# A change to a kernel

A Trainium2 kernel in raw Bass. Each change is traced through the code before it is run; then its result is given, and at the end why.

## The inputs

From the reference program:

~~~python
kernel_name = 'mk_prb_d1_jaxref_r8_0bf9f9'
~~~

The reference program's inputs, by name, type and shape:

~~~text
L0_attn_hidden_states: float32 [2, 1024, 512]
L0_attn_W_in: float32 [2048, 512]
L0_attn_conv_w: float32 [1024, 4]
L0_attn_conv_b: float32 [1024]
L0_attn_Wx: float32 [64, 1024]
L0_attn_dt_ln_w: float32 [32]
L0_attn_b_ln_w: float32 [16]
L0_attn_c_ln_w: float32 [16]
L0_attn_Wdt: float32 [1024, 32]
L0_attn_dt_bias: float32 [1024]
L0_attn_A: float32 [1024, 16]
L0_attn_D_param: float32 [1024]
L0_attn_W_out: float32 [512, 1024]
L0_ffn_qweight_gu: uint32 [64, 2752]
L0_ffn_qzeros_gu: uint32 [4, 344]
L0_ffn_scales_gu: float32 [4, 2752]
L0_ffn_g_idx_gu: int32 [512]
L0_ffn_qweight_down: uint32 [172, 512]
L0_ffn_qzeros_down: uint32 [10, 64]
L0_ffn_scales_down: float32 [10, 512]
L0_ffn_g_idx_down: int32 [1376]
~~~

## The kernel

This version passes the check below. Parts that the changes do not touch are left out, as marked.

~~~python
from contextlib import ExitStack
import concourse.bass as bass
from concourse import mybir
ALU = mybir.AluOpType
ACT = mybir.ActivationFunctionType
F32 = mybir.dt.float32
F32R = mybir.dt.float32r
U32 = mybir.dt.uint32
I32 = mybir.dt.int32
P = 128
T = 512
HID = 512
KT = HID // P
D = 1024
NC = D // P
N = 16
R = 32
XP = R + 2 * N
TAPS = 4
HALO = TAPS - 1
F = 1376
NF = -(-F // P)
GROUP = 128
G_GU = HID // GROUP
G_D = F // GROUP
EPS_LN = 1e-5
EPS_RMS = 1e-6
PAIR = 2
SPC = N // PAIR
STEPS = NC * SPC
FIRST = 0
NA, NBR = 3, 3
NDA, NHB = 6, 3
NGATE = 4
NCV = 3
HEAD = 8
EXP_LEAD = 2
POOL_LAG = 3
SUM_LAG = 3
G_STEP = [-6, 0] + [10 + (25 * j) // 8 for j in range(NF - 2)]
UP_STEP = [s + 1 for s in G_STEP]
DOWN_STEP = [8, 12] + [s + 5 for s in G_STEP[2:]]
HIGH_STEP = [-3, 10] + [s + 2 for s in UP_STEP[2:]]
GATE_STEP = [-9, -7, -4, 4, 11, 20, 27, 37]
EARLY = -10
DTZ_STEP = [13 * q - 4 for q in range(1, NC // 2)]
ROWS_STEP = 60
LOAD_X_STEP = 10
LN_STEP = 30
XT_STEP = [38, 38, 39, 39]
U_STEP = [41 + (10 * c) // 7 for c in range(NC)]
WX_STEP = [s + 5 for s in U_STEP]
MS_STEP = 57
DTZ0_STEP = 59
WOUT_STEP = [SPC * (c + 1) + 6 for c in range(NC - 1)] + [6]
PREADD = [s % 4 != 3 for s in range(STEPS)]
DA_SLOT = [s % NDA for s in range(STEPS)]
HB_SLOT = [s % NHB for s in range(STEPS - 1)] + [1]
def since(slots, s):
    return next(d for d in range(1, STEPS) if slots[s - d] == slots[s])
def at(steps, s):
    return [n for n, x in enumerate(steps) if x == s]
def width(j):
    return min(P, F - j * P)
def block_items(s):
    return ([("g", j) for j in at(G_STEP, s)] + [("up", j) for j in at(UP_STEP, s)]
            + [("gate", c) for c in at(GATE_STEP, s)])
def items(s):
    order = block_items(s)
    for k in (0, 1):
        order += [("dtz", 2 * q + 2 + k) for q in at(DTZ_STEP, s - k)]
    order += [("down", j) for j in at(DOWN_STEP, s)]
    order += [("xt", t) for t in at(XT_STEP, s)]
    order += [("u", c) for c in at(U_STEP, s)]
    if s == MS_STEP:
        order.append(("ms", 0))
    if s == DTZ0_STEP:
        order += [("dtz", 0), ("dtz", 1)]
    order += [("wout", c) for c in at(WOUT_STEP, s)]
    if s - STEPS >= EARLY:
        order += block_items(s - STEPS)
    return order
ITERATION = [*range(HEAD, STEPS), *range(HEAD)]
ALL_ITEMS = [x for s in ITERATION for x in items(s)]
AHEAD = {x for s in range(EARLY, HEAD) for x in block_items(s)} | {("wout", NC - 1)}
E_ORDER = [x for s in range(EARLY, STEPS) for x in block_items(s) if x[0] != "up"]
PSUM_ORDER = [x for x in ALL_ITEMS if x[0] not in ("down", "wout")]
RING_A = [x for x in ALL_ITEMS if x[0] in ("gate", "u", "wout")]
RING_B = [x for x in ALL_ITEMS if x[0] in ("g", "up", "down")]
PSUM_PRE = PSUM_ORDER.index(("xt", 0))
A_PRE, B_PRE = RING_A.index(("u", 0)), RING_B.index(("g", 0))
FOR_NEXT = {x for x in ALL_ITEMS if x[0] == "u" or x in AHEAD and x[0] != "wout"}
UNIT = {("u", c): c for c in range(NC)}
UNIT |= {("gate", c): NC + c for c in range(NC)}
UNIT |= {("wout", c): 2 * NC + c for c in range(NC)}
UNIT |= {("g", j): 3 * NC + 2 * j for j in range(NF)}
UNIT |= {("up", j): 3 * NC + 2 * j + 1 for j in range(NF)}
UNIT |= {("down", j): 3 * NC + 2 * NF + j for j in range(NF)}
UNITS = len(UNIT)
KIND = {n: kind for kind, n in UNIT.items()}
VEC_LINKS = 110
ACT_LINKS = 4
def build(nc, x, W_in, conv_w, conv_b, Wx, dt_ln_w, b_ln_w, c_ln_w, Wdt, dt_bias, A, D_param, W_out,
          qw_gu, qz_gu, sc_gu, idx_gu, qw_d, qz_d, sc_d, idx_d, consts, out):
    tokens = x.shape[0] * x.shape[1]
    BLOCKS = tokens // T
    PER_SEQ = x.shape[1] // T
    LAST = BLOCKS - 1
    assert LAST > 0
    assert len(RING_A) % NA == 0 and len(RING_B) % NBR == 0 and len(set(ALL_ITEMS)) == len(ALL_ITEMS)
    x_tok = x.rearrange("b (k t p) h -> (b k) t p h", p=P, t=T // P)
    out_tok = out.rearrange("b (k t p) h -> (b k) t p h", p=P, t=T // P)
    ctx = ExitStack()
    with ctx:
        def sb(name, shape, dt=F32):
            return ctx.enter_context(nc.sbuf_tensor(name, shape, dt))
        def sem(name):
            return ctx.enter_context(nc.semaphore(name))
        units = nc.dram_tensor("weight_units", [UNITS, P, 2 * T], F32, kind="Internal").ap()
        bc_dram = nc.dram_tensor("bc_rows", [2 * N, T], F32, kind="Internal").ap()
# ... lines 121 to 135 left out
        y_hl = sb("y_hl", [P, 2, T], F32R)
        u_raw = sb("u_raw", [P, NCV, T + HALO])
        conv = sb("conv", [P, NCV, T])
        e_cg = sb("e_cg", [P, T])
        sp_l = sb("sp_l", [P, 2, T])
        delta = sb("delta", [P, 4, T])
# ... lines 142 to 167 left out
        ps = ctx.enter_context(nc.psum_tensor("ps", [P, 8, T], F32))
        acc = ps[:, 0:4, :]
        PB = [ps[:, 4, :], ps[:, 5, :]]
        Y = ps[:, 6, :]
        M = ps[:, 7, :]
# ... lines 173 to 184 left out
        p_full = sem("p_full"); p_read = [sem("p_read0"), sem("p_read1")]
        exp_done = sem("exp_done"); dbu_done = sem("dbu_done"); scan_done = sem("scan_done")
        p_done = sem("p_done"); pair_added = sem("pair_added"); nsum_done = sem("nsum_done")
        bb_full = [sem(f"bb_full{g}") for g in range(SPC)]
        cb_full = [sem(f"cb_full{g}") for g in range(SPC)]
        bc_stored = sem("bc_stored")
        sp_ready = sem("sp_ready"); delta_ready = sem("delta_ready"); du_ready = sem("du_ready")
        ud_ready = sem("ud_ready"); y_added = sem("y_added"); y_gated = sem("y_gated")
        yh_ready = sem("yh_ready"); yl_ready = sem("yl_ready"); wout_done = sem("wout_done")
        gate_ready = sem("gate_ready")
        h_ready = sem("h_ready"); hh_ready = sem("hh_ready"); hl_ready = sem("hl_ready")
        down_done = sem("down_done")
        ln_full = sem("ln_full"); ln_var = sem("ln_var"); ln_pow = sem("ln_pow")
        ln_stats = sem("ln_stats"); ln_norm = sem("ln_norm")
        xh_ready = sem("xh_ready"); xt_ready = sem("xt_ready")
        cv_ready = sem("cv_ready"); ue_ready = sem("ue_ready"); u_ready = sem("u_ready")
        sq_ready = sem("sq_ready"); xdn_ready = sem("xdn_ready")
        rows_full = sem("rows_full"); rows_added = sem("rows_added"); rows_left = sem("rows_left")
        vec_link = sem("vec_link"); act_link = sem("act_link")
        def step_no(i, s):
            return STEPS * i + (STEPS + s + 1)
        def chunk_no(i, c):
            return NC * i + (NC + c + 1)
        def added_no(i, s):
            return sum(PREADD) * i + sum(PREADD[k] if k >= 0 else 0 for k in range(s + 1)) if s >= 0 else (
                sum(PREADD) * i - sum(PREADD[k] for k in range(STEPS + s + 1, STEPS)))
        def limit(base, m):
            return cst[:, base:base + 1] if m is FIRST else cst[:, bass.ds(m + base, 1)]
        def wait(eng, semaphore, count):
            if not (isinstance(count, int) and count <= 0):
                eng.wait_ge(semaphore, count)
        def iteration(i, kind):
            back = kind in AHEAD
            return (0, -1) if i is None else (i, -back)
        def psum_at(i, shift, kind):
            pos = PSUM_ORDER.index(kind)
            bank, size = pos % 2, len(PSUM_ORDER)
            per = len(range(bank, size, 2))
            prologue = len([k for k in range(PSUM_PRE, size) if k % 2 == bank])
            return (bank, size * i + (size * shift + size - PSUM_PRE + pos + 1),
                    per * i + (per * shift + prologue + pos // 2 + 1))
        def psum_use(i, kind):
            return psum_at(*iteration(i, kind), kind)
        def psum_free(eng, i, kind):
            bank, _, nth = psum_use(i, kind)
            wait(eng, p_read[bank], nth - 1)
        def fill(ring, pre, slots, i, shift, kind):
            pos = ring.index(kind)
            per = len(ring) // slots
            prologue = len([k for k in range(pre, len(ring)) if k % slots == pos % slots])
            left_out = (len([k for k in range(pos % slots, pos, slots) if ring[k] in FOR_NEXT])
                        if isinstance(i, int) and i + shift == LAST else 0)
            return pos % slots, per * i + (per * shift + prologue + pos // slots + 1 - left_out)
        def unit_slot(eng, i, kind):
            if kind in RING_A:
                slot, times = fill(RING_A, A_PRE, NA, *iteration(i, kind), kind)
                eng.wait_ge(a_full[slot], 16 * times)
                return ring_a, slot
            slot, times = fill(RING_B, B_PRE, NBR, *iteration(i, kind), kind)
            eng.wait_ge(b_full[slot], 16 * times)
            return ring_b, slot
        WORDS = 2 * F * KT
# ... lines 247 to 261 left out
        LOW = 32
# ... lines 263 to 271 left out
        STAGES = len(stage)
        w_int, w_deq = [ud[:, 0, :], ud[:, 1, :]], [sp_l[:, 0, :], sp_l[:, 1, :]]
        ZEROED = 10
        lnx = [conv[:, 0, :], conv[:, 1, :], conv[:, 2, :], e_cg[:]]
        DEQ = 3 * NC
        def unit_view(tile, n):
            kind, k = KIND[n]
            if kind in ("g", "up") and width(k) < P:
                return tile.rearrange("p a (k f) -> p a k f", k=KT)[:, :, :, 0:width(k)]
            if kind == "down":
                return tile[0:width(k)]
            return tile
        def unit_dram(n):
            return unit_view(units[n].rearrange("p (a t) -> p a t", a=2), n)
        def unit_used(sp, i, shift, kind):
            if kind[0] == "down":
                wait(sp, down_done, NF * i + (NF * shift + kind[1] + 1))
            elif kind == ("wout", NC - 1):
                wait(sp, wout_done, chunk_no(i, NC * shift + NC - 1))
            elif kind[0] == "wout":
                wait(sp, wout_done, chunk_no(i, NC * shift + kind[1]))
            else:
                wait(sp, p_full, psum_at(i, shift, kind)[1])
        def load_down_words(sp):
            full = F // P
            for r in range(8):
                for tile, lo, hi in ((dword_tiles[0], 0, NC), (dword_tiles[1], NC, full)):
                    sp.dma_start(tile[r:P:8, 0:hi - lo, :].bitcast(U32),
                                 qw_d[P // 8 * lo:P // 8 * hi, :].rearrange("(j w) f -> w j f", w=P // 8)
                                 ).then_inc(dwords_full, 16)
                sp.dma_start(dwords[full][r:F - full * P:8, :], qw_d[P // 8 * full:, :]).then_inc(dwords_full, 16)
        def out_project(pe, into_acc, i, c):
            _, slot = unit_slot(pe, i, ("wout", c % NC))
            pe.wait_ge(yl_ready, chunk_no(i, c))
            into_acc(ring_a, slot, P, y_hl, wout_done, last_of_block=c == -1)
        block = ctx.enter_context(nc.Block())
        @block.sync
        def _(sp):
            def load_x(m, block_no):
                for t in range(KT):
                    sp.dma_start(lnx[t], x_tok[block_no, t]).then_inc(ln_full, 16)
# ... lines 313 to 333 left out
            def load(i, shift, kind):
# ... lines 335 to 340 left out
                if shift and ring[before][0] == "wout" and before >= pre:
                    sp.wait_ge(full[pos % slots], 16 * fill(ring, pre, slots, 0, -1, ring[before])[1])
                elif not (shift and before < pre):
                    unit_used(sp, i, shift - (before < 0), ring[before])
# ... lines 345 to 349 left out
            for kind in RING_A[-NA:]:
                if kind[0] == "wout":
                    slot, times = fill(RING_A, A_PRE, NA, 0, -1, kind)
                    sp.wait_ge(a_full[slot], 16 * times)
            def iteration_loads(i, final=False):
                for s in ITERATION:
                    if s == ROWS_STEP:
                        if final:
                            sp.wait_ge(rows_left, 16 * KT * i + 16)
                        else:
                            sp.wait_ge(u_ready, NC * i + 2 * NC)
                        for t in range(KT):
                            sp.dma_start(lnx[t], x_tok[i, t]).then_inc(rows_full, 16)
# ... lines 363 to 372 left out
        def _(pe):
            def parts3(psum, stat, mov, start, stop):
                for k, (a, b) in enumerate(((0, 0), (0, 1), (1, 0))):
                    last = nc.tensor.matmul(psum, stat(a), mov(b), start=start and k == 0, stop=stop and k == 2,
                                            skip_group_check=True)
                return last
# ... lines 379 to 424 left out
            def project(i, kind, bank, w):
                ring, slot = unit_slot(pe, i, kind)
                psum_free(pe, i, kind)
                for f in range(KT):
                    last = parts3(PB[bank][0:w, :], lambda a: ring[:, slot, a, f * P:f * P + w],
                                  lambda b: xT[:, b, f, :], f == 0, f == KT - 1)
                last.then_inc(p_full, 1)
            def into_acc(ring, slot, rows, hl, done, first=False, last_of_block=False):
                for t in range(KT):
                    last = parts3(acc[:, t, :], lambda a: hl[0:rows, a, t * P:(t + 1) * P],
                                  lambda b: ring[0:rows, slot, b, :], first, last_of_block)
                last.then_inc(done, 1)
            def transposes(i, t):
                kind = ("xt", t)
                bank, _, _ = psum_use(i, kind)
                psum_free(pe, i, kind)
                for f in range(KT):
                    last = nc.tensor.transpose(PB[bank][:, f * P:(f + 1) * P], lnx[t][:, f * P:(f + 1) * P], ident)
                last.then_inc(p_full, 1)
            def x_project(m, c):
                if c == 0:
                    wait(pe, xdn_ready, m)
                pe.wait_ge(u_ready, NC * m + (c + 1))
                last = nc.tensor.matmul(M[0:XP, :], WxT[:, c, :], u[:, c, :], start=(c == 0), stop=(c == NC - 1),
                                        skip_group_check=True)
                if c == NC - 1:
                    last.then_inc(wx_done, 1)
            def mean_squares(i, m):
                bank, _, _ = psum_use(i, ("ms", 0))
                psum_free(pe, i, ("ms", 0))
                pe.wait_ge(sq_ready, m + 1)
                nc.tensor.matmul(PB[bank], mean_m[0:XP, :], sp_l[0:XP, 0, :], start=True, stop=True,
                                 skip_group_check=True).then_inc(p_full, 1)
            def delta_rows(i, c, m):
                bank, _, _ = psum_use(i, ("dtz", c))
                psum_free(pe, i, ("dtz", c))
                if m is not None:
                    pe.wait_ge(xdn_ready, m + 1)
                nc.tensor.matmul(PB[bank], WdtT[:, c * P:(c + 1) * P], xdn[:], start=True, stop=True,
                                 skip_group_check=True).then_inc(p_full, 1)
            def state_sum(i, s):
# ... lines 466 to 476 left out
                last.then_inc(nsum_done, 1)
            def mlp(i, s):
                for kind in block_items(s):
                    bank, _, _ = psum_use(i, kind)
                    project(i, kind, bank, width(kind[1]) if kind[0] in ("g", "up") else P)
            def front(i, m, s):
                for t in at(XT_STEP, s):
                    if t == 0:
                        pe.wait_ge(ln_norm, m + 1)
                    transposes(i, t)
                for c in at(U_STEP, s):
                    if c == 0:
                        pe.wait_ge(xt_ready, KT * m + KT)
                    bank, _, _ = psum_use(i, ("u", c))
                    project(i, ("u", c), bank, P)
                for c in at(WX_STEP, s):
                    x_project(m, c)
                if s == MS_STEP:
                    mean_squares(i, m)
                if s == DTZ0_STEP:
                    delta_rows(i, 0, m)
                    delta_rows(i, 1, m)
            def step(i, s, first=False, final=False):
                if not first or s >= SUM_LAG:
                    state_sum(i, s - SUM_LAG)
                mlp(i, s)
                for k in (0, 1):
                    for q in at(DTZ_STEP, s - k):
                        delta_rows(i, 2 * q + 2 + k, None)
                for j in at(DOWN_STEP, s):
                    _, slot = unit_slot(pe, i, ("down", j))
                    pe.wait_ge(hl_ready, NF * i + (j + 1))
                    if j == 0:
                        pe.wait_ge(rows_added, KT * i + KT)
                    into_acc(ring_b, slot, width(j), h_hl, down_done, first=j == 0)
                if s >= HEAD and not final:
                    front(i, i + 1, s)
                for c in at(WOUT_STEP, s):
                    if c < NC - 1:
                        out_project(pe, into_acc, i, c)
                    elif not first:
                        out_project(pe, into_acc, i, -1)
                if s - STEPS >= EARLY and not final:
                    mlp(i + 1, s - STEPS)
# ... lines 521 to 537 left out
        def _(act):
            links = [0, 0, 0]
            def link(ins, i):
                links[i is not None] += 1
                ins.then_inc(act_link, 1)
                n = links[i is not None]
                act.wait_ge(act_link, n if i is None else ACT_LINKS * i + (links[0] + n))
            act.dma_start(wx_nat, Wx).then_inc(wsmall_full, 16)
            act.dma_start(wdt_nat, Wdt.rearrange("(c p) r -> p c r", p=P)).then_inc(wsmall_full, 16)
# ... lines 547 to 561 left out
            def layer_norm(m):
                act.wait_ge(ln_stats, m + 1)
                for t in range(KT):
                    last = nc.scalar.activation(lnx[t], lnx[t], ACT.Identity, bias=nmr[:, t:t + 1],
                                                scale=rstd[:, t:t + 1])
                last.then_inc(ln_norm, 1)
            for n in range(UNITS):
                if n == NC:
                    layer_norm(FIRST)
                if n < DEQ:
                    act.wait_ge(prep_mm, n + 1)
# ... lines 573 to 578 left out
                nc.scalar.copy(unit_view(stage[n % STAGES][:, 0:1, :], n), unit_view(src, n)).then_inc(prep_hi, 1)
            act.sem_inc(exp_done, STEPS)
            act.sem_inc(ud_ready, NC)
            act.sem_inc(yh_ready, NC)
            act.sem_inc(rows_left, 16)
            def x_high(i, t):
                bank, full, _ = psum_use(i, ("xt", t))
                act.wait_ge(p_full, full)
                nc.scalar.copy(xT[:, 0, :, t * P:(t + 1) * P],
                               PB[bank].rearrange("p (k t) -> p k t", k=KT)).then_inc(xh_ready, 1)
            def u_evacuate(i, m, c):
                bank, full, _ = psum_use(i, ("u", c))
                act.wait_ge(p_full, full)
                if m is not FIRST or c >= NCV:
                    act.wait_ge(u_ready, NC * m + (c - NCV + 1))
                nc.scalar.copy(u_raw[:, c % NCV, HALO:], PB[bank])
                nc.scalar.activation(conv[:, c % NCV, :], PB[bank], ACT.Identity, bias=cb[:, c:c + 1],
                                     scale=cw[:, c, TAPS - 1:TAPS]).then_inc(p_read[bank], 1)
            def u_tanh(m, c):
                act.wait_ge(cv_ready, NC * m + (c + 1))
                if m is not FIRST or c >= 1:
                    act.wait_ge(u_ready, NC * m + c)
                nc.scalar.activation(e_cg[:], conv[:, c % NCV, :], ACT.Tanh).then_inc(ue_ready, 1)
            def squares(m):
                act.wait_ge(wx_done, m + 1)
                if m is not FIRST:
                    act.wait_ge(delta_ready, NC // 2 * m)
                nc.scalar.activation(sp_l[0:XP, 0, :], M[0:XP, :], ACT.Square).then_inc(sq_ready, 1)
            def root_mean(i, m):
                bank, full, _ = psum_use(i, ("ms", 0))
                act.wait_ge(p_full, full)
                nc.scalar.activation(sp_l[0:XP, 0, :], PB[bank][0:XP, :], ACT.Sqrt,
                                     bias=eps_rms[0:XP, :]).then_inc(p_read[bank], 1)
            def store_bc(m):
                act.wait_ge(xdn_ready, m + 1)
                act.dma_start(bc_dram, xdn[R:XP, :]).then_inc(bc_stored, 16)
            def softplus_in(i, c, pairs, chunks):
                if i is not None:
                    act.wait_ge(delta_ready, pairs)
                    act.wait_ge(du_ready, chunks)
                bank, full, _ = psum_use(i, ("dtz", c))
                act.wait_ge(p_full, full)
                nc.scalar.activation(delta[:, c % 4, :], PB[bank], ACT.Identity, bias=dtb[:, c:c + 1])
                nc.scalar.activation(sp_l[:, c % 2, :], PB[bank], ACT.Abs,
                                     bias=dtb[:, c:c + 1]).then_inc(p_read[bank], 1)
            def softplus(i, q):
                for c in (2 * q, 2 * q + 1):
                    bank, _, read = psum_use(i, ("dtz", c))
                    act.wait_ge(p_read[bank], read)
                link(nc.scalar.activation(sp_l[:], sp_l[:], ACT.Exp, scale=-1.0), i)
                nc.scalar.activation(sp_l[:], sp_l[:], ACT.Ln, bias=1.0).then_inc(sp_ready, 1)
            def skip(i, c):
                act.wait_ge(yl_ready, chunk_no(i, c - 2))
                act.wait_ge(u_ready, NC * i + (c + 1))
                nc.scalar.activation(ud[:, c % 2, :], u[:, c % NC, :], ACT.Copy,
                                     scale=dpar[:, c % NC:c % NC + 1]).then_inc(ud_ready, 1)
            def y_high(i, c):
                act.wait_ge(y_gated, chunk_no(i, c))
                act.wait_ge(wout_done, chunk_no(i, c - 1))
                nc.scalar.copy(y_hl[:, 0, :], ud[:, c % 2, :]).then_inc(yh_ready, 1)
            def broadcast(i, rows, tile, g, full):
                act.dma_start(tile[:, g * PAIR:(g + 1) * PAIR, :],
                              bc_dram[rows + g * PAIR:rows + (g + 1) * PAIR, :].partition_broadcast(P)
                              ).then_inc(full[g], 16)
            def rows(i, g):
                act.wait_ge(dbu_done, step_no(i, g - SPC))
                broadcast(i, 0, B_bc, g, bb_full)
                act.wait_ge(p_done, step_no(i, g - SPC))
                broadcast(i, N, C_bc, g, cb_full)
            def rows_leave(i):
                for t in range(KT):
                    act.wait_ge(rows_added, KT * i + (t + 1))
                    act.dma_start(out_tok[loop_block[0], t], lnx[t]).then_inc(rows_left, 16)
            def decay(i, s):
                c, g = divmod(s, SPC)
                if g == 0:
                    act.wait_ge(delta_ready, NC // 2 * i + (c // 2 + 1))
                act.wait_ge(nsum_done, step_no(i, s - since(DA_SLOT, s)))
                for k in range(PAIR):
                    last = nc.scalar.activation(dA[:, DA_SLOT[s], k, :], delta[:, c % 4, :], ACT.Exp,
                                                scale=A_sb[:, c, g * PAIR + k:g * PAIR + k + 1])
                last.then_inc(exp_done, 1)
            def tanh_buffer_free(i, kind):
                pos = E_ORDER.index(kind)
                before, n = E_ORDER[pos - 1]
                if before == "g":
                    wait(act, h_ready, NF * i + (n + 1 - NF * (pos == 0)))
                else:
                    act.wait_ge(gate_ready, chunk_no(i, n - NC * (pos == 0)))
            def mlp(i, s):
                for j in at(G_STEP, s - 1):
                    w = width(j)
                    bank, full, _ = psum_use(i, ("g", j))
                    act.wait_ge(p_full, full)
                    wait(act, h_ready, NF * i + j)
                    tanh_buffer_free(i, ("g", j))
                    nc.scalar.activation(ffn_e[0:w, :], PB[bank][0:w, :], ACT.Tanh, scale=0.5)
                    nc.scalar.mul(ffn_g[0:w, :], PB[bank][0:w, :], 0.5).then_inc(p_read[bank], 1)
                for j in at(UP_STEP, s - 1):
                    w = width(j)
                    bank, full, _ = psum_use(i, ("up", j))
                    act.wait_ge(p_full, full)
                    wait(act, hl_ready, NF * i + j)
                    nc.scalar.copy(ffn_u[0:w, :], PB[bank][0:w, :]).then_inc(p_read[bank], 1)
                for j in at(HIGH_STEP, s):
                    w = width(j)
                    act.wait_ge(h_ready, NF * i + (j + 1))
                    wait(act, down_done, NF * i + j)
                    nc.scalar.copy(h_hl[0:w, 0, :], ffn_u[0:w, :]).then_inc(hh_ready, 1)
                for c in at(GATE_STEP, s - 1):
                    bank, full, _ = psum_use(i, ("gate", c))
                    act.wait_ge(p_full, full)
                    tanh_buffer_free(i, ("gate", c))
                    act.wait_ge(y_gated, chunk_no(i, c - NGATE))
                    nc.scalar.activation(ffn_e[:], PB[bank], ACT.Tanh, scale=0.5)
                    nc.scalar.mul(gate[:, c % NGATE, :], PB[bank], 0.5).then_inc(p_read[bank], 1)
            def front(i, m, s):
                for t in at(XT_STEP, s - 1):
                    x_high(i, t)
                for c in at(U_STEP, s - 1):
                    u_evacuate(i, m, c)
                for c in at(U_STEP, s - 3):
                    u_tanh(m, c)
                if s == MS_STEP:
                    squares(m)
                    root_mean(i, m)
                if s == DTZ0_STEP:
                    store_bc(m)
                if s == DTZ0_STEP + 1:
                    softplus_in(i, 0, NC // 2 * m, NC * m - 2)
                    softplus_in(i, 1, NC // 2 * m, NC * m - 2)
                    softplus(i, 0)
                if s == DTZ0_STEP + 2:
                    act.wait_ge(bc_stored, 16 * (m + 1))
                    rows(m, 0)
                    rows(m, 1)
            def step(i, s, first=False, final=False):
                c, g = divmod(s, SPC)
                if s + 2 < SPC:
                    rows(i, s + 2)
                if s + EXP_LEAD < STEPS:
                    decay(i, s + EXP_LEAD)
                elif not final:
                    decay(i + 1, s + EXP_LEAD - STEPS)
                if g == 4 and not (first and c == 0):
                    y_high(i, c - 1)
                if g == 6 and not (final and c == NC - 1):
                    skip(i, c + 1)
                mlp(i, s)
                for k in (0, 1):
                    for q in at(DTZ_STEP, s - 1 - k):
                        softplus_in(i, 2 * q + 2 + k, NC // 2 * i + (q + 1), NC * i + max(2 * q, 1))
                for q in at(DTZ_STEP, s - 3):
                    softplus(i, q + 1)
                if s == LN_STEP + 2 and not final:
                    layer_norm(i + 1)
                if s >= HEAD and not final:
                    front(i, i + 1, s)
                if s - STEPS >= EARLY and not final:
                    mlp(i + 1, s - STEPS)
                if s == HEAD - 1 and not first:
                    rows_leave(i)
            for k in range(STAGES):
                act.wait_ge(stored[k], 16 * len(range(k, UNITS, STAGES)))
            for s in range(XT_STEP[0], STEPS):
                front(None, FIRST, s)
                if s - STEPS >= EARLY:
                    mlp(0, s - STEPS)
            skip(0, 0)
            for s in range(EXP_LEAD):
                decay(0, s)
            loop_block = [None]
            for s in range(HEAD):
                step(0, s, True)
            with act.Fori(0, LAST) as i:
                links[1] = 0
                loop_block[0] = i
                for s in range(HEAD, STEPS):
                    step(i, s)
                for s in range(HEAD):
                    step(i + 1, s)
            assert links[1] == ACT_LINKS, links
            links[1], loop_block[0] = 0, LAST
            for s in range(HEAD, STEPS):
                step(LAST, s, final=True)
            y_high(BLOCKS, -1)
            rows_leave(BLOCKS)
            act.wait_ge(rows_left, 16 * KT * BLOCKS + 16)
            act.wait_ge(bc_stored, 16 * BLOCKS)
        @block.gpsimd
        def _(pool):
            for tile in (sc_parts, z_rows, pick, dsc_parts, dz_rows, dpick, WdtT[:], xdn[:], carry[:], halo[:]):
                nc.gpsimd.memset(tile.bitcast(F32), 0.0).then_inc(zeroed, 1)
            def rsqrt_var(m):
                pool.wait_ge(ln_var, m + 1)
                nc.gpsimd.tensor_tensor(rstd[:], rstd[:], minus_half.broadcast_to([P, KT]),
                                        ALU.pow).then_inc(ln_pow, 1)
            rsqrt_var(FIRST)
            for n in range(DEQ, UNITS):
                pool.wait_ge(prep_hi, n + 1)
                nc.gpsimd.tensor_tensor(unit_view(stage[n % STAGES][:, 1:2, :], n),
                                        unit_view(w_deq[n % 2].rearrange("p (a t) -> p a t", a=1), n),
                                        unit_view(stage[n % STAGES][:, 0:1, :], n).bitcast(F32),
                                        ALU.subtract).then_inc(prep_lo, 1)
            pool.sem_inc(dbu_done, STEPS)
            pool.sem_inc(yl_ready, NC)
            def y_low(i, c):
                pool.wait_ge(yh_ready, chunk_no(i, c))
                nc.gpsimd.tensor_tensor(y_hl[:, 1, :], ud[:, c % 2, :], y_hl[:, 0, :].bitcast(F32),
                                        ALU.subtract).then_inc(yl_ready, 1)
            def mlp(i, s):
                for j in at(HIGH_STEP, s - 1):
                    w = width(j)
                    pool.wait_ge(hh_ready, NF * i + (j + 1))
                    nc.gpsimd.tensor_tensor(h_hl[0:w, 1, :], ffn_u[0:w, :], h_hl[0:w, 0, :].bitcast(F32),
                                            ALU.subtract).then_inc(hl_ready, 1)
            def pair_sum(i, s):
                if PREADD[s]:
                    pool.wait_ge(p_done, step_no(i, s))
                    nc.gpsimd.tensor_tensor(dA[:, DA_SLOT[s], 0, :], dA[:, DA_SLOT[s], 0, :], dA[:, DA_SLOT[s], 1, :],
                                            ALU.add).then_inc(pair_added, 1)
            def step(i, s, first=False, final=False):
                c, g = divmod(s, SPC)
                if g == 0:
                    pool.wait_ge(du_ready, NC * i + (c + 1))
                if c == 0:
                    pool.wait_ge(bb_full[g], 16 * (i + 1))
                pool.wait_ge(p_done, step_no(i, s - since(HB_SLOT, s)))
                nc.gpsimd.tensor_tensor(hb[:, HB_SLOT[s], :, :], B_bc[:, g * PAIR:(g + 1) * PAIR, :],
                                        du[:, c % 2, :].unsqueeze(1).broadcast_to([P, PAIR, T]),
                                        ALU.mult).then_inc(dbu_done, 1)
                if not first or s >= POOL_LAG:
                    pair_sum(i, s - POOL_LAG)
                if g == 5 and not (first and c == 0):
                    y_low(i, c - 1)
                mlp(i, s)
                if s == LN_STEP + 1 and not final:
                    rsqrt_var(i + 1)
                if s - STEPS >= EARLY and not final:
                    mlp(i + 1, s - STEPS)
            for s in range(EARLY, 0):
                mlp(0, s)
            for s in range(HEAD):
                step(0, s, True)
            with pool.Fori(0, LAST) as i:
                for s in range(HEAD, STEPS):
                    step(i, s)
                for s in range(HEAD):
                    step(i + 1, s)
            for s in range(HEAD, STEPS):
                step(LAST, s, final=True)
            for s in range(STEPS - POOL_LAG, STEPS):
                pair_sum(LAST, s)
            y_low(BLOCKS, -1)
        @block.vector
        def _(dve):
            links = [0, 0]
            def link(ins, i=None):
                links[i is not None] += 1
                ins.then_inc(vec_link, 1)
                n = links[i is not None]
                dve.wait_ge(vec_link, n if i is None else VEC_LINKS * i + (links[0] + n))
            def group_rows(idx, groups, tmp, pick_rows, n, parts):
                link(nc.vector.tensor_scalar(tmp, idx.bitcast(I32), 0.0, float(groups), ALU.is_lt, ALU.mult))
                link(nc.vector.tensor_tensor(tmp, tmp, idx.bitcast(I32), ALU.add))
                link(nc.vector.tensor_scalar(tmp, tmp, 0.0, float(groups - 1), ALU.max, ALU.min))
                for lo in range(parts):
                    link(nc.vector.tensor_scalar(pick_rows[LOW * lo:LOW * lo + groups, :], tmp,
                                                 row_col[0:groups, :], None, ALU.is_equal))
            def scale_rows(raw, zero_words, zeros, groups, parts, rows):
                zv = zeros.rearrange("g (w k) -> g w k", k=8)
                for k in range(8):
                    last = nc.vector.tensor_scalar(zv[:, :, k], zero_words, 4 * k, 15, ALU.logical_shift_right,
                                                   ALU.bitwise_and)
                link(last)
                nc.vector.tensor_scalar(rows[0:groups, :], zeros, 1.0, None, ALU.add)
                link(nc.vector.tensor_copy(parts[0:groups, :], raw))
                nc.vector.tensor_tensor(parts[LOW:LOW + groups, :], raw, parts[0:groups, :].bitcast(F32),
                                        ALU.subtract)
            dve.wait_ge(const_full, 16)
            link(nc.vector.tensor_copy(shift[:], row_col))
            link(nc.vector.tensor_scalar(shift[:], shift[:], 7, 2, ALU.bitwise_and, ALU.logical_shift_left))
            dve.wait_ge(zeroed, ZEROED)
            def low_part(n):
                dve.wait_ge(prep_hi, n + 1)
                nc.vector.tensor_tensor(stage[n % STAGES][:, 1, :], ps[:, n % 4, :],
                                        stage[n % STAGES][:, 0, :].bitcast(F32), ALU.subtract).then_inc(prep_lo, 1)
            def ln_statistics(i, m):
                dve.wait_ge(ln_full, 16 * KT * (m + 1))
                for t in range(KT):
                    last = nc.vector.bn_stats(st6[:, t, :], lnx[t])
                link(last, i)
                nc.vector.memset(rstd[:], 0.0)
                for t in range(KT):
                    last = nc.vector.bn_aggr(mv[:, t, :], st6[:, t, :])
                link(last, i)
                nc.vector.tensor_scalar(rstd[:], mv[:, :, 1], EPS_LN, None, ALU.add).then_inc(ln_var, 1)
            def ln_bias(m):
                dve.wait_ge(ln_pow, m + 1)
                nc.vector.scalar_tensor_tensor(nmr[:], mv[:, :, 0], -1.0, rstd[:], ALU.mult,
                                               ALU.mult).then_inc(ln_stats, 1)
            for n in range(NC):
                low_part(n)
# ... lines 882 to 892 left out
            for n in range(DEQ, UNITS):
# ... lines 894 to 898 left out
                if kind == "down":
# ... lines 900 to 903 left out
                    Z, S, W = ps[0:w, 4 + n % 4, :], ps[0:w, n % 4, :], w_deq[n % 2][0:w, :]
# ... lines 905 to 912 left out
                rows = w if kind == "down" else P
                link(nc.vector.tensor_scalar(wi, src, shift[0:rows, :], 15, ALU.logical_shift_right,
                                             ALU.bitwise_and))
                dve.wait_ge(prep_mm, n + 1)
                link(nc.vector.tensor_tensor(wi.bitcast(F32), wi, Z, ALU.subtract))
                if d >= 2:
                    dve.wait_ge(prep_lo, n - 1)
                nc.vector.tensor_tensor(W, wi.bitcast(F32), S, ALU.mult).then_inc(prep_w, 1)
                if n == DEQ + 4:
                    dve.wait_ge(dscale_full, 48)
                    group_rows(didx, G_D, gate[0:G_D, 0:3, :].rearrange("p a t -> p (a t)")[:, 0:F], dpick, F, 2)
                    scale_rows(dsc_raw, dqz_raw, dz_int, G_D, dsc_parts, dz_rows)
                    nc.vector.memset(st6[:], 0.0).then_inc(dscale_split, 1)
            dve.sem_inc(scan_done, STEPS)
            dve.sem_inc(p_done, STEPS)
            dve.sem_inc(y_added, NC)
            dve.sem_inc(y_gated, NC)
            dve.sem_inc(gate_ready, NC)
            dve.sem_inc(rows_added, KT)
            def x_low(i, t):
                bank, _, _ = psum_use(i, ("xt", t))
                m_count = (t + 1) if i is None else KT * i + (KT + t + 1)
                dve.wait_ge(xh_ready, m_count)
                nc.vector.tensor_tensor(xT[:, 1, :, t * P:(t + 1) * P],
                                        PB[bank].rearrange("p (k t) -> p k t", k=KT),
                                        xT[:, 0, :, t * P:(t + 1) * P].bitcast(F32), ALU.subtract
                                        ).then_inc(p_read[bank], 1)
                if t == KT - 1:
                    for b in range(2):
                        _, _, read = psum_use(i, ("xt", KT - 2 + b))
                        dve.wait_ge(p_read[psum_use(i, ("xt", KT - 2 + b))[0]], read)
                    dve.sem_inc(xt_ready, KT)
            def taps(i, m, c):
                bank, _, read = psum_use(i, ("u", c))
                dve.wait_ge(p_read[bank], read)
                link(nc.vector.tensor_scalar(u_raw[:, c % NCV, 0:HALO], halo[:, c, :],
                                             limit(lim0, m), limit(lim0 + nlim, m),
                                             ALU.min, ALU.max), i)
                nc.vector.tensor_copy(halo[:, c, :], u_raw[:, c % NCV, T:T + HALO])
                for k in range(TAPS - 1):
                    ins = nc.vector.scalar_tensor_tensor(conv[:, c % NCV, :], u_raw[:, c % NCV, k:k + T],
                                                         cw[:, c, k:k + 1], conv[:, c % NCV, :], ALU.mult, ALU.add)
                    if k < TAPS - 2:
                        link(ins, i)
                ins.then_inc(cv_ready, 1)
            def u_silu(i, m, c):
                dve.wait_ge(ue_ready, NC * m + (c + 1))
                if m is not FIRST:
                    dve.wait_ge(ud_ready, NC * m + (c + 1))
                nc.vector.scalar_tensor_tensor(u[:, c, :], e_cg[:], 1.0, conv[:, c % NCV, :], ALU.add,
                                               ALU.mult).then_inc(u_ready, 1)
            def norm_rows(i, m):
                bank, _, read = psum_use(i, ("ms", 0))
                dve.wait_ge(p_read[bank], read)
                if m is not FIRST:
                    dve.wait_ge(bc_stored, 16 * m)
                link(nc.vector.reciprocal(sp_l[0:XP, 0, :], sp_l[0:XP, 0, :]), i)
                nc.vector.scalar_tensor_tensor(xdn[0:XP, :], M[0:XP, :], lnw[0:XP, 0:1], sp_l[0:XP, 0, :],
                                               ALU.mult, ALU.mult).then_inc(xdn_ready, 1)
            def delta_pair(pairs, q=0):
                dve.wait_ge(sp_ready, pairs + 1)
                z = delta[:, q % 2 * 2:q % 2 * 2 + 2, :]
                nc.vector.scalar_tensor_tensor(z, z, 0.0, sp_l[:], ALU.max, ALU.add).then_inc(delta_ready, 1)
            def du_rows(c, chunks, pairs):
                if chunks is not FIRST:
                    dve.wait_ge(dbu_done, SPC * chunks + (STEPS - SPC))
                dve.wait_ge(delta_ready, pairs + 1)
                dve.wait_ge(u_ready, chunks + 1)
                nc.vector.tensor_tensor(du[:, c % 2, :], delta[:, c % 4, :], u[:, c, :],
                                        ALU.mult).then_inc(du_ready, 1)
            def keep_state(i, s):
                c, g = divmod(s % STEPS, SPC)
                dve.wait_ge(scan_done, step_no(i, s))
                n = c * N + g * PAIR
                return nc.vector.tensor_copy(carry[:, n:n + PAIR], hb[:, HB_SLOT[s], :, T - 1])
            def times_c(i, s):
                c, g = divmod(s, SPC)
                if c == 0:
                    dve.wait_ge(cb_full[g], 16 * (i + 1))
                nc.vector.tensor_tensor(dA[:, DA_SLOT[s], :, :], hb[:, HB_SLOT[s], :, :],
                                        C_bc[:, g * PAIR:(g + 1) * PAIR, :], ALU.mult).then_inc(p_done, 1)
            loop_block = [None]
            def mlp(i, s):
                for j in at(UP_STEP, s - 1):
                    w = width(j)
                    for kind in (("g", j), ("up", j)):
                        bank, _, read = psum_use(i, kind)
                        dve.wait_ge(p_read[bank], read)
                    link(nc.vector.scalar_tensor_tensor(ffn_g[0:w, :], ffn_e[0:w, :], 1.0, ffn_g[0:w, :],
                                                        ALU.add, ALU.mult), loop_block[0])
                    nc.vector.tensor_tensor(ffn_u[0:w, :], ffn_g[0:w, :], ffn_u[0:w, :],
                                            ALU.mult).then_inc(h_ready, 1)
                for c in at(GATE_STEP, s - 1):
                    bank, _, read = psum_use(i, ("gate", c))
                    dve.wait_ge(p_read[bank], read)
                    nc.vector.scalar_tensor_tensor(gate[:, c % NGATE, :], ffn_e[:], 1.0, gate[:, c % NGATE, :],
                                                   ALU.add, ALU.mult).then_inc(gate_ready, 1)
            def front(i, m, s):
                for t in at(XT_STEP, s - 1):
                    x_low(i, t)
                for c in at(U_STEP, s - 2):
                    taps(i, m, c)
                for c in at(U_STEP, s - 4):
                    u_silu(i, m, c)
                if s == MS_STEP + 1:
                    norm_rows(i, m)
                if s == DTZ0_STEP + 2:
                    delta_pair(NC // 2 * m)
                if s == STEPS - 1:
                    du_rows(0, NC * m, NC // 2 * m)
            def add_rows(i):
                dve.wait_ge(rows_full, 16 * KT * i)
                dve.wait_ge(wout_done, chunk_no(i, -1))
                for t in range(KT):
                    nc.vector.tensor_tensor(lnx[t], acc[:, t, :], lnx[t], ALU.add).then_inc(rows_added, 1)
            def gated_y(i, c):
                dve.wait_ge(nsum_done, step_no(i, SPC * (c + 1) - 1))
                dve.wait_ge(ud_ready, chunk_no(i, c))
                dve.wait_ge(gate_ready, chunk_no(i, c))
                nc.vector.tensor_tensor(ud[:, c % 2, :], Y, ud[:, c % 2, :], ALU.add).then_inc(y_added, 1)
                dve.wait_ge(y_added, chunk_no(i, c))
                nc.vector.tensor_tensor(ud[:, c % 2, :], ud[:, c % 2, :], gate[:, c % NGATE, :],
                                        ALU.mult).then_inc(y_gated, 1)
            def step(i, s, first=False, final=False):
                loop = None if first else loop_block[0]
                c, g = divmod(s, SPC)
                if g == 0:
                    states = carry[:, c * N:(c + 1) * N]
                    link(nc.vector.tensor_scalar(states, states, limit(lim0, i), limit(lim0 + nlim, i), ALU.min,
                                                 ALU.max), loop)
                if g == 3 and not (first and c == 0):
                    gated_y(i, c - 1)
                dve.wait_ge(exp_done, step_no(i, s))
                dve.wait_ge(dbu_done, step_no(i, s))
                before = not first or s >= 1
                for k in range(PAIR):
                    if k == 1 and before:
                        keep_state(i, s - 1).then_inc(vec_link, 1)
                        links[loop is not None] += 1
                        mark = links[loop is not None]
                    n = c * N + g * PAIR + k
                    last = nc.vector.tensor_tensor_scan(hb[:, HB_SLOT[s], k, :], dA[:, DA_SLOT[s], k, :],
                                                        hb[:, HB_SLOT[s], k, :], carry[:, n:n + 1],
                                                        ALU.mult, ALU.add)
                last.then_inc(scan_done, 1)
                if before:
                    dve.wait_ge(vec_link, mark if loop is None else VEC_LINKS * loop + (links[0] + mark))
                    times_c(i, s - 1)
                mlp(i, s)
                for q in at(DTZ_STEP, s - 4):
                    delta_pair(NC // 2 * i + (q + 1), q + 1)
                if g == 5 and c < NC - 1:
                    du_rows(c + 1, NC * i + (c + 1), NC // 2 * i + (c + 1) // 2)
                if s == LN_STEP and not final:
                    ln_statistics(i, i + 1)
                if s == LN_STEP + 2 and not final:
                    ln_bias(i + 1)
                if s == HEAD - 1 and not first:
                    add_rows(i)
                if s >= HEAD and not final:
                    front(i, i + 1, s)
                if s - STEPS >= EARLY and not final:
                    mlp(i + 1, s - STEPS)
            for s in range(XT_STEP[0], STEPS):
                front(None, FIRST, s)
                if s - STEPS >= EARLY:
                    mlp(0, s - STEPS)
            for s in range(HEAD):
                step(0, s, True)
            with dve.Fori(0, LAST) as i:
                links[1] = 0
                loop_block[0] = i
                for s in range(HEAD, STEPS):
                    step(i, s)
                for s in range(HEAD):
                    step(i + 1, s)
            assert links[1] == VEC_LINKS, links
            links[1], loop_block[0] = 0, LAST
            for s in range(HEAD, STEPS):
                step(LAST, s, final=True)
            link(keep_state(LAST, STEPS - 1), LAST)
            times_c(LAST, STEPS - 1)
            gated_y(BLOCKS, -1)
            add_rows(BLOCKS)
_INS = ["L0_attn_hidden_states", "L0_attn_W_in", "L0_attn_conv_w", "L0_attn_conv_b", "L0_attn_Wx",
# ... lines 1098 to 1101 left out
def constants(batch, length):
    import numpy as np
    per = length // T
    blocks = batch * per
    mean = np.zeros((P, P), np.float32)
    for lo, hi in ((0, R), (R, R + N), (R + N, XP)):
        mean[lo:hi, lo:hi] = 1.0 / (hi - lo)
    limits = [0.0 if m % per == 0 else 3.0e38 for m in range(blocks)]
    cols = [np.eye(P, dtype=np.float32), mean, np.arange(P, dtype=np.float32)[:, None],
            np.full((P, 1), -0.5, np.float32), np.full((P, 1), EPS_RMS, np.float32)]
    cols += [np.tile(np.array([v], np.float32), (P, 1)) for v in limits + [-v for v in limits]]
    return np.concatenate(cols, axis=1)
def kernel(**inputs):
# ... lines 1115 to 1119 left out
    for name in _INS:
        a = np.ascontiguousarray(inputs[name])
        arrays[name] = a
        args.append(nc.dram_tensor(name, a.shape, mybir.dt.from_np(a.dtype), kind="ExternalInput").ap())
    shape = arrays[_INS[0]].shape
    arrays["consts"] = constants(shape[0], shape[1])
    args.append(nc.dram_tensor("consts", arrays["consts"].shape, F32, kind="ExternalInput").ap())
    args.append(nc.dram_tensor("out", shape, F32, kind="ExternalOutput").ap())
# ... lines 1128 to 1131 left out
~~~

## The check

Each version is built for the chip and then run in the instruction-level simulator with its race detector on. The run must end, and the outputs must be finite and agree with the reference within bounds. A version can fail by a data race, a semaphore race, a deadlock, NaN or inf, wrong values, a read of memory that it has not written, or a refusal by the build. The simulator fills memory that was never written with NaN and refuses most reads of bytes that still belong to an earlier tile.

## Change 1, to the kernel above

~~~diff
--- before.py
+++ after.py
@@ -197,7 +197,7 @@
         ln_full = sem("ln_full"); ln_var = sem("ln_var"); ln_pow = sem("ln_pow")
         ln_stats = sem("ln_stats"); ln_norm = sem("ln_norm")
         xh_ready = sem("xh_ready"); xt_ready = sem("xt_ready")
-        cv_ready = sem("cv_ready"); ue_ready = sem("ue_ready"); u_ready = sem("u_ready")
+        cv_ready = sem("cv_ready"); ue_ready = sem("ue_ready"); u_ready = sem("u_ready"); silu_clear = sem("silu_clear")
         sq_ready = sem("sq_ready"); xdn_ready = sem("xdn_ready")
         rows_full = sem("rows_full"); rows_added = sem("rows_added"); rows_left = sem("rows_left")
         vec_link = sem("vec_link"); act_link = sem("act_link")
@@ -792,6 +792,17 @@
                     pool.wait_ge(hh_ready, NF * i + (j + 1))
                     nc.gpsimd.tensor_tensor(h_hl[0:w, 1, :], ffn_u[0:w, :], h_hl[0:w, 0, :].bitcast(F32),
                                             ALU.subtract).then_inc(hl_ready, 1)
+            def u_silu(m, c):
+                pool.wait_ge(ue_ready, NC * m + (c + 1))
+                if m is not FIRST:
+                    pool.wait_ge(ud_ready, NC * m + (c + 1))
+                    pool.wait_ge(du_ready, NC * m + (c + 1 - NC))
+                pool.sem_inc(silu_clear, 1)
+                nc.gpsimd.scalar_tensor_tensor(u[:, c, :], e_cg[:], 1.0, conv[:, c % NCV, :], ALU.add,
+                                               ALU.mult).then_inc(u_ready, 1)
+            def front(m, s):
+                for c in at(U_STEP, s - 4):
+                    u_silu(m, c)
             def pair_sum(i, s):
                 if PREADD[s]:
                     pool.wait_ge(p_done, step_no(i, s))
@@ -814,10 +825,14 @@
                 mlp(i, s)
                 if s == LN_STEP + 1 and not final:
                     rsqrt_var(i + 1)
+                if s >= HEAD and not final:
+                    front(i + 1, s)
                 if s - STEPS >= EARLY and not final:
                     mlp(i + 1, s - STEPS)
-            for s in range(EARLY, 0):
-                mlp(0, s)
+            for s in range(XT_STEP[0], STEPS):
+                front(FIRST, s)
+                if s - STEPS >= EARLY:
+                    mlp(0, s - STEPS)
             for s in range(HEAD):
                 step(0, s, True)
             with pool.Fori(0, LAST) as i:
@@ -955,12 +970,6 @@
                     if k < TAPS - 2:
                         link(ins, i)
                 ins.then_inc(cv_ready, 1)
-            def u_silu(i, m, c):
-                dve.wait_ge(ue_ready, NC * m + (c + 1))
-                if m is not FIRST:
-                    dve.wait_ge(ud_ready, NC * m + (c + 1))
-                nc.vector.scalar_tensor_tensor(u[:, c, :], e_cg[:], 1.0, conv[:, c % NCV, :], ALU.add,
-                                               ALU.mult).then_inc(u_ready, 1)
             def norm_rows(i, m):
                 bank, _, read = psum_use(i, ("ms", 0))
                 dve.wait_ge(p_read[bank], read)
@@ -1012,8 +1021,6 @@
                     x_low(i, t)
                 for c in at(U_STEP, s - 2):
                     taps(i, m, c)
-                for c in at(U_STEP, s - 4):
-                    u_silu(i, m, c)
                 if s == MS_STEP + 1:
                     norm_rows(i, m)
                 if s == DTZ0_STEP + 2:
~~~

### Trace

1. The hunks, in order.
- Semaphores: a new name `silu_clear`.
- Pool: a new `u_silu(m, c)` reads `e_cg` and `conv[c % NCV]`, writes `u[:, c, :]`, waits on `ue_ready`, `ud_ready` and `du_ready`, and increments `silu_clear` and `u_ready`. A new `front(m, s)` calls it at `U_STEP + 4`.
- Pool `step`: `front(i + 1, s)` after `rsqrt_var` and before the next block's `mlp`.
- Pool prologue: the loop now runs s = 38..63, with `mlp(0, s - STEPS)` from s = 54.
- Vector: `u_silu` is deleted with its waits on `ue_ready` and `ud_ready`, and so is its call in `front`.

2. Operands. `nc.gpsimd.scalar_tensor_tensor(u[:, c, :], e_cg[:], 1.0, conv[:, c % NCV, :], ALU.add, ALU.mult)` has two [128, 512] fp32 inputs and one output. `conv` and `e_cg` are made by `sb`, so they are in SBUF. The line creating `u` is left out, but `u` feeds a matmul as moving operand, which TensorE reads from SBUF. The Trainium skill (GPSIMD Engine Reference) bars that engine from PSUM, and no operand here is in PSUM. Does the engine have this instruction form? The printed Pool code uses only `tensor_tensor` and `memset`, and the Trainium skill does not say either way for this form. That stays a residual risk with no line that shows a refusal.

3. Who writes the inputs before the read? ACT's `u_tanh` writes `e_cg` and increments `ue_ready`, after `act.wait_ge(cv_ready, NC * m + (c + 1))`. `cv_ready` comes from the last tap on Vector, which finishes `conv[c % 3]`. Pool waits `ue_ready >= NC*m + c + 1`. For m = 0, c = 0 this is 1, and for m = 1, c = 7 it is 16, each exactly that tanh. Both inputs are ordered before the read.

4. Could ACT overwrite an input too early? `u_tanh(m, c)` waits `u_ready >= NC*m + c`, so `e_cg` is rewritten only after Pool finished chunk c-1. `u_evacuate` for chunk c waits `u_ready >= NC*m + c - 2`, so `conv[c % 3]` is rewritten only after chunk c-3. At m = 1, c = 0 the value is 6, chunk 5 of the earlier block, which has slot 2. Slot 0 belonged to chunk 6. However, Sync waits `u_ready >= NC*i + 2*NC` before it refills all of `lnx` (the same `conv` and `e_cg`), and the later layer norm and transposes go through that refill, so chunk 6 is long finished. No open access there.

5. `u_raw` and `halo`: evacuation of chunk c+3 used to follow Vector's own `u_silu`. Does anything in `taps` lose protection? The chain is now taps, `cv_ready`, tanh, `ue_ready`, Pool, `u_ready`. The `halo` copy that reads `u_raw` precedes two linked operations and the incrementing one on the same Vector queue. The read is therefore over before `cv_ready`.

6. Overwriting `u[c]` of the previous block. It has three readers.
- ACT's `skip(m-1, c)` increments `ud_ready`, which starts at NC = 8; after that skip it holds 8 + 8(m-1) + c + 1 = 8m + c + 1. Pool waits for just that.
- Vector's `du_rows` for chunk c of block m-1 makes `du_ready` 8(m-1) + c + 1. Pool waits `NC * m + (c + 1 - NC)`, the same number. This wait replaces the lost order on Vector. At m = 1, c = 0 it is 1; at c = 7 it is 8.
- PE's `x_project` of block m-1 ends in `wx_done`, then squares, root, `xdn_ready`, dtz, softplus, `delta_ready` and `du_rows`, so `du_ready` carries it.
All three close.

7. Readers of the new `u`: `x_project`, `skip` and `du_rows` all wait `u_ready` to at least c + 1 in their block. For `du_rows(0, NC * m, ...)` on Vector at step 63 the wait is NC*m + 1. Previously Vector wrote and read `u`, and that wait already existed, so it now orders across engines. `u_ready` has one incrementer among the printed lines, Pool in chunk order; chunk c+1 cannot start before `u_ready` c, since its tanh waits on it. No wait can be met by a different increment.

8. Is `u` used as staging in preparation? The `stage` list is left out. ACT waits on every `stored[k]` before its first `front`, and Pool's first write follows `ue_ready` from that ACT front. An alias would be ordered by this path.

9. Deadlock. With c = 0..7, `U_STEP` is 41, 42, 43, 45, 46, 48, 49, 51. Taps are at Vector +2, tanh at ACT +3, Pool at +4: 45, 46, 47, 49, 50, 52, 53, 55. ACT step 45 runs tanh of chunk 1 and needs Pool step 45. Pool step 45 needs ACT step 44 for `ue_ready` and `yh_ready`, `p_done(42)` from Vector step 43, and older `ud_ready` and `du_ready`. No ACT step 45 result is needed. Vector step 45 needs only the `dbu_done` at the start of Pool step 45.

10. Late chunks. Chunk 7 in Pool step 55 waits `du_ready` from Vector step 53 (g = 5, c = 6) and `ud_ready` from `skip(i, 7)` in ACT step 54. That skip waits `yl_ready` of chunk 5, issued in Pool step 53 ahead of its `front`. That `y_low` needs `y_high(5)` in ACT step 52, before ACT's own front there. Tanh of chunk 6 in ACT step 52 needs Pool chunk 5 in step 52, whose needs are tanh 5 at ACT 51, `skip(i, 5)` at ACT 38 and `du_rows(5)` at Vector 37. Chunk 6 in Pool 53 needs `skip(i, 6)` at ACT 46 and `du_rows(6)` at Vector 45. Every dependence points back.

11. PE and Pool: `x_project(6)` at PE step 54 needs Pool 53, which needs tanh at ACT 52 and `u` projection 6 at PE 49. `decay(56)` in ACT 54 needs the state sum of step 50, from PE 53. The waits inside `state_sum` are left out; a wait on `pair_added` would be met by Pool step 53 before its front. No cycle among printed lines.

12. Prologue. Pool's s = 54..63 gives `mlp(0, -10..-1)`, the old range. `front(FIRST, s)` issues chunks at 45..55, with only `ue_ready` waited. ACT's and Vector's prologue fronts supply it and need `u_ready` in return, never a Pool action from `step`. HIGH_STEP -3 falls at s = 62, after chunk 7.

13. Other counts. `u_silu` had no `link`, so `VEC_LINKS` stays 110. `silu_clear` has no waiter in the printed code, so its increment delays nobody. In the final pass `final` blocks `front`, so 8 increments per block remain.

14. Forecast: the riskiest new access is Pool's write of `u[:, c, :]` against Vector's `du_rows`, and `pool.wait_ge(du_ready, NC * m + (c + 1 - NC))` closes it. The arithmetic is unchanged, and no race or cycle was found. The remaining doubt is the instruction form on this engine; a pass is expected.

Verdict before the run: it passes the check (chance of passing: 71 in 100).

### Result

The version was refused by the build.

~~~text
ValueError: I-5246: Engine Pool is invalid for TensorScalarPtr instruction. Must be DVE. A scalar_tensor_tensor runs only on the Vector engine (DVE), and the compiler refuses the program. Use nc.vector.scalar_tensor_tensor
  line 768, in build: @block.gpsimd
  line 833, in _: front(FIRST, s)
  line 805, in front: u_silu(m, c)
  line 801, in u_silu: nc.gpsimd.scalar_tensor_tensor(u[:, c, :], e_cg[:], 1.0, conv[:, c % NCV, :], ALU.add,
~~~

## Trying a fix

The message refuses a `scalar_tensor_tensor` on Pool: the instruction belongs to the Vector engine. Its traceback runs through `front(FIRST, s)` to the call that writes `u[:, c, :]`, the line by which the change moved the product off Vector. Step 2 left this form open. No other printed Pool code uses it. This repair forms (`e_cg` + 1) * `conv` with an instruction that Pool already runs. As `e_cg` * `conv` + `conv` it takes two `tensor_tensor` calls, with ALU.mult and ALU.add, both forms printed there. The second reads the product in `u`, so it needs a completion wait. `silu_clear` has no waiter; moved to the product, it reaches NC * m + (c + 1) for chunk c. The separate `sem_inc` must go, since it would count each chunk twice.

~~~diff
--- before.py
+++ after.py
@@ -798,7 +798,9 @@
                     pool.wait_ge(ud_ready, NC * m + (c + 1))
                     pool.wait_ge(du_ready, NC * m + (c + 1 - NC))
-                pool.sem_inc(silu_clear, 1)
-                nc.gpsimd.scalar_tensor_tensor(u[:, c, :], e_cg[:], 1.0, conv[:, c % NCV, :], ALU.add,
-                                               ALU.mult).then_inc(u_ready, 1)
+                nc.gpsimd.tensor_tensor(u[:, c, :], e_cg[:], conv[:, c % NCV, :],
+                                        ALU.mult).then_inc(silu_clear, 1)
+                pool.wait_ge(silu_clear, NC * m + (c + 1))
+                nc.gpsimd.tensor_tensor(u[:, c, :], u[:, c, :], conv[:, c % NCV, :],
+                                        ALU.add).then_inc(u_ready, 1)
             def front(m, s):
                 for c in at(U_STEP, s - 4):
~~~

Both new calls are `tensor_tensor`, which the printed Pool code already uses, so the refusal should go. The counts are one `silu_clear` and one `u_ready` per chunk, and the product is written only after the waits for old readers of `u`. Rounding changes slightly near `e_cg` = -1, by about one fp32 rounding of `conv`. The remaining risk is a race or cycle that the refused build hid, mainly in left-out lines; a pass is likely. Chance of passing: 84 in 100.

The patched version passed the check.

The run confirms that the build accepts the two `tensor_tensor` calls and that values and counts hold; the patched version was not run on a chip. For the check, the patch cures the fault and keeps the work on Pool. It gives up the single instruction. For a chip, "so it needs a completion wait" is not proven: each core reads back its own partitions, and no run left out the wait on `silu_clear`.

## Why change 1 failed

The deciding rule comes from the message: this three-input form with a scalar belongs to the Vector engine alone, wherever its operands lie. Before the change the same arithmetic stood on `nc.vector`, which met that rule. The refusal is by form, so no ordering or semaphore count enters into it.

On a chip. The build refuses this version, so no program exists and nothing reaches a chip.

The trace in hindsight. Step 2 is the one that went wrong. It asked the deciding question, "Does the engine have this instruction form?", noted that "The printed Pool code uses only `tensor_tensor` and `memset`", and left it as a risk "with no line that shows a refusal". Step 14 then weighed it as a doubt behind a pass. The operands' memory was checked, but the legality of the form was left open.

The printed code pointed the other way. Every printed `scalar_tensor_tensor` of the passing kernel is on `nc.vector`, and Pool's arithmetic is `tensor_tensor` throughout. That is strong evidence but not the rule itself, which the message supplies.

The counts of step 6 hold: the wait on `du_ready` runs from 1 to 8 at m = 1. Step 4 names a guard that comes too late for its own case: at i = 0 the Sync wait is for `u_ready` 16, which counts block 1's own chunks. Its conclusion still holds. ACT's `decay` of block 0 comes before that evacuation and waits on `delta_ready`, which needs `x_project` of all eight chunks of block 0. The patched version keeps these waits and passed, though no run tested that ordering alone.

To carry over. When a change moves an instruction from the Vector engine to Pool, check that the instruction form itself exists on Pool, apart from its operands' memory. `scalar_tensor_tensor` is Vector only, while this kernel's plain `tensor_tensor` calls build on Pool.
